# A change to a kernel

A Trainium2 kernel in raw Bass. Each change is traced through the code before it is run; then its result is given, and at the end why.

## The inputs

From the reference program:

~~~python
kernel_name = 'mk_gnn_ffn_d1_gnn_r32_2bf8f6'
~~~

The reference program's inputs, by name, type and shape:

~~~text
x: float32 [50000, 768]
src: int32 [25000]
dst: int32 [25000]
L0_gnn_W: float32 [64, 64]
L0_gnn_attn_l: float32 [1, 12, 64]
L0_gnn_attn_r: float32 [1, 12, 64]
L0_gnn_W_res: float32 [64, 64]
L0_ffn_moe0_W1: float32 [768, 96]
L0_ffn_moe0_b1: float32 [96]
L0_ffn_moe0_W2: float32 [96, 768]
L0_ffn_moe0_b2: float32 [768]
L0_ffn_A1_W: float32 [5, 768, 96]
L0_ffn_A1_b: float32 [5, 96]
L0_ffn_A2_W: float32 [5, 96, 768]
L0_ffn_A2_b: float32 [5, 768]
L0_ffn_G_W: float32 [6, 768, 2]
L0_ffn_mids: int32 [64]
~~~

## The kernel

This version passes the check below. Parts that the changes do not touch are left out, as marked.

~~~python
import numpy as np
import concourse.bass as bass
from concourse import mybir
from contextlib import ExitStack
N_NODES = 50000
N_EDGES = 25000
D = 768
HEADS = 12
DH = D // HEADS
HID = 96
NCLS = 6
NEXP = 5
P = 128
NC = D // P
HC = P // DH
PAIR = 2
RING = 4
U = PAIR * RING
NT = -(-N_NODES // (P * U)) * U
NP = NT * P
EC = -(-N_EDGES // (P * RING)) * RING
EP = EC * P
PAD_NODE = NP - 1
NO_ROW = 1 << 20
BIG = 1e30
EPS = 1e-5
N_MEMSETS = 7
SLOPE = 0.2
GT0 = [[0, 1, 0, 0, 1, 0], [0, 1, 0, 0, 0, 1], [0, 0, 1, 0, 1, 0],
       [0, 0, 1, 0, 0, 1], [0, 0, 0, 1, 1, 0], [0, 0, 0, 1, 0, 1]]
PAIRS = [[(j - 1, k - 1) for j in range(1, 6) for k in range(1, 6) if j != k and g[j] and g[k]] for g in GT0]
def turns(eng, n, drain):
    yield 0
    yield 1
    with eng.Fori(2, n) as b:
        yield b
    for b in range(drain):
        yield n + b
def settle(eng):
    eng.nop(nofuse=True)
def exists(t, n):
    return not isinstance(t, int) or 0 <= t < n
def at_least(eng, sem, value):
    if not isinstance(value, int) or value > 0:
        eng.wait_ge(sem, value)
def gnn_ffn_kernel(nc, x, edges, dst_next, dst_a, dst_row, dst_first, dst_last,
# ... lines 47 to 50 left out
    ALU = mybir.AluOpType
    ACT = mybir.ActivationFunctionType
    AX = mybir.AxisListType
    ds = bass.ds
    with ExitStack() as ctx:
        def sb(name, shape, dt=f32):
            return ctx.enter_context(nc.sbuf_tensor(name, shape, dt))
        def sem(name):
            return ctx.enter_context(nc.semaphore(name))
        sco_d = nc.dram_tensor("score_scratch", [HEADS, 2, EP], f32).ap()
        sta_d = nc.dram_tensor("stat_scratch", [4, EP], f32).ap()
        rec_d = nc.dram_tensor("rec_scratch", [EP, HEADS], f32).ap()
        agg_d = nc.dram_tensor("agg_scratch", [EP, D], f32).ap()
        row_d = nc.dram_tensor("row_scratch", [NP, 1], i32).ap()
        cls_d = nc.dram_tensor("cls_scratch", [NCLS, D], f32).ap()
        x_ring = sb("x_ring", [P, U, D])
        g_ring = sb("g_ring", [P, U, D])
        y_ring = sb("y_ring", [P, U, D])
        n12 = sb("n12", [P, 4, D])
        n1 = n12[:, 0:2, :]
        n2 = n12[:, 2:4, :]
        t1 = sb("t1", [P, 2, D])
        t2 = sb("t2", [P, 2, D])
        o_buf = sb("o_buf", [P, RING, D])
        ident = sb("ident", [P, P])
        wg_bd = sb("wg_bd", [P, P])
# ... lines 77 to 79 left out
        v_sb = sb("v_sb", [P, NC * (2 * HEADS + 2)])
        ones = sb("ones", [P, P])
        sv = sb("sv", [P, 2 * HEADS])
        w1_sb = sb("w1_sb", [P, NC, HID])
        b1_sb = sb("b1_sb", [HID, 1])
        w2_sb = sb("w2_sb", [HID + 1, D])
        w2_hi = sb("w2_hi", [HID + 1, D], f32r)
        w2_lo = sb("w2_lo", [HID + 1, D], f32r)
        h_sb = sb("h_sb", [HID, 2, P])
        h_hi = sb("h_hi", [HID + 1, 2, P], f32r)
        h_lo = sb("h_lo", [HID + 1, 2, P], f32r)
        half = sb("half", [P, 1])
        junk = sb("junk", [P, D])
        e_all = sb("e_all", [P, EC, 4], i32)
        e_slot = sb("e_slot", [P, RING, 4], i32)
        dsta = sb("dsta", [P, EC], i32)
        dstn = sb("dstn", [P, EC], i32)
        dstf = sb("dstf", [P, EC])
        dstbf = sb("dstbf", [P, EC])
        tmp_f = sb("tmp_f", [P, EC])
        last_f = sb("last_f", [P, EC])
        bn_a = sb("bn_a", [P, 2, 2, 2, 6])
        mv_a = sb("mv_a", [P, 2, 4])
        scores = sb("scores", [P, 2 * HEADS, EC])
        mv = sb("mv", [P, 4, EC])
        flat_t2 = t2[:, :, :].rearrange("p a b -> p (a b)")
        mve = flat_t2[:, 0:4 * EC].rearrange("p (n e) -> p n e", n=4)
        std = flat_t2[:, 4 * EC:6 * EC].rearrange("p (n e) -> p n e", n=2)
        sc_row = sb("sc_row", [HEADS, RING, 2 * P])
        rec = n12[:, :, :].rearrange("p a b -> p (a b)")[:, 0:EC * HEADS].rearrange("p (e h) -> p e h", h=HEADS)
        same = sb("same", [P, EC])
        same_n = sb("same_n", [P, EC])
        in_first = junk[:, 0:EC]
        in_last = junk[:, EC:2 * EC]
        pen = junk[:, 2 * EC:3 * EC]
# ... lines 115 to 128 left out
        rec_b = sb("rec_b", [P, RING, HEADS])
        wgt = sb("wgt", [P, 2, HEADS])
# ... lines 131 to 133 left out
        cont_m = sb("cont_m", [P, 2, P])
        nrow = sb("nrow", [P, U], i32)
        has = sb("has", [P, U])
        bn1 = sb("bn1", [P, 2, 2, 6])
        mv1 = sb("mv1", [P, U, 2])
        sum2 = sb("sum2", [P, U])
        nmean2 = sb("nmean2", [P, U])
        ssq2 = sb("ssq2", [P, U])
        ve1 = sb("ve1", [P, U])
        ve2 = sb("ve2", [P, U])
        r1 = sb("r1", [P, U])
        r2 = sb("r2", [P, U])
        nm1 = sb("nm1", [P, U])
# ... lines 147 to 153 left out
        hm = sb("hm", [HID + 1, 2, NEXP, NCLS])
        lg = sb("lg", [NCLS, NCLS, 2])
        gt = sb("gt", [NCLS, 16])
        flat_scores = scores[:, :, :].rearrange("p a b -> p (a b)")
        co = flat_scores[0:NCLS, 0:3 * D].rearrange("p (a c) -> p a c", a=3)
        cls_x = flat_scores[0:NCLS // PAIR, 3 * D:(3 + PAIR) * D].rearrange("p (a c) -> p a c", a=PAIR)
        ps = ctx.enter_context(nc.psum_tensor("ps", [P, 8, 512], f32))
        def pair(n):
            return ps[:, 2 * n:2 * n + 2, :].rearrange("p a b -> p (a b)")[:, 0:D]
        l_const = sem("l_const")
        l_edges = sem("l_edges")
        s_memset = sem("s_memset")
        s_attn = sem("s_attn")
# ... lines 167 to 203 left out
        d_rb = [sem(f"d_rb{u}") for u in range(RING)]
        s_wgt = sem("s_wgt")
        s_msg = sem("s_msg")
# ... lines 207 to 212 left out
        d_x = [sem(f"d_x{u}") for u in range(RING)]
        d_nr = [sem(f"d_nr{u}") for u in range(RING)]
        d_g = [sem(f"d_g{u}") for u in range(RING)]
        d_out = [sem(f"d_out{u}") for u in range(2)]
        s_bn1 = sem("s_bn1")
        s_ag1 = sem("s_ag1")
        s_ve1 = sem("s_ve1")
        s_r1 = sem("s_r1")
        s_nm1 = sem("s_nm1")
        s_n1 = sem("s_n1")
        s_tp1 = sem("s_tp1")
        s_te1 = sem("s_te1")
# ... lines 225 to 227 left out
        s_y = sem("s_y")
# ... lines 229 to 233 left out
        s_n2 = sem("s_n2")
        s_tp2 = sem("s_tp2")
        s_te2 = sem("s_te2")
        s_up = sem("s_up")
        s_h = sem("s_h")
        s_hhi = sem("s_hhi")
        s_hlo = sem("s_hlo")
        s_down = sem("s_down")
        s_o = sem("s_o")
        l_cls = sem("l_cls")
        s_clsx = sem("s_clsx")
        d_clsx = sem("d_clsx")
        l_clsx = sem("l_clsx")
        s_clst = sem("s_clst")
# ... lines 248 to 261 left out
        NCONST = 12
        VW = 2 * HEADS + 2
        OFF = 2 * HEADS
# ... lines 265 to 267 left out
        work = g_ring[:, :, :].rearrange("p a b -> p (a b)")[:, 0:HEADS * EC].rearrange("p (h e) -> p h e", h=HEADS)
        stat_rows = y_ring[:, :, :].rearrange("p a b -> p (a b)")[0:EC // 2, 0:8 * P]\
            .rearrange("c (n i e) -> c n i e", n=4, i=2)
        block = ctx.enter_context(nc.Block())
        @block.sync
        def _(sp):
            sp.dma_start(ident[:], eye).then_inc(l_const, 16)
            sp.dma_start(w_dup[:, 0:DH], w_gnn).then_inc(l_const, 16)
            sp.dma_start(w_dup[:, DH:P], w_gnn).then_inc(l_const, 16)
            sp.dma_start(attn_sb[:], attn).then_inc(l_const, 16)
            sp.dma_start(wg_bd[:], w_gnn_bd).then_inc(l_const, 16)
            sp.dma_start(wr_bd[:], w_res_bd).then_inc(l_const, 16)
            sp.dma_start(w1_sb[:], w1.rearrange("(c p) h -> p c h", p=P)).then_inc(l_const, 16)
            sp.dma_start(b1_sb[:], b1.rearrange("(p a) -> p a", a=1)).then_inc(l_const, 16)
            sp.dma_start(w2_sb[0:HID, :], w2).then_inc(l_const, 16)
            sp.dma_start(w2_sb[HID:HID + 1, :], b2.rearrange("(a c) -> a c", a=1)).then_inc(l_const, 16)
            sp.dma_start(rowi[:, 0, :], dst_first.to_broadcast([HEADS, P])).then_inc(l_const, 16)
            sp.dma_start(rowi[:, 1, :], dst_last.to_broadcast([HEADS, P])).then_inc(l_const, 16)
            sp.dma_start(gw_sb[:], gw.rearrange("(c p) g -> p c g", p=P)).then_inc(l_cls, 16)
# ... lines 287 to 330 left out
            for b in turns(sp, NT // U, 2):
                for u in range(U):
                    t = b * U + u
                    if u % PAIR == 0 and exists(t, NT):
# ... lines 335 to 338 left out
                        sp.dma_start(x_ring[:, u:u + PAIR, :],
                                     x_v[ds(b * RING + j, 1)].rearrange("q p k c -> p (q k) c")).then_inc(d_x[j], 16)
                        at_least(sp, d_g[j], 32 * b)
                        sp.dma_start(nrow[:, u:u + PAIR],
                                     row_v[ds(b * RING + j, 1)].rearrange("q p k -> p (q k)")).then_inc(d_nr[j], 16)
                    to = t - 11
                    if (u - 11) % PAIR == 1 and exists(to, NT):
                        v = (u - 11) % U // PAIR
                        sp.wait_ge(s_o, to + 1)
                        s = v % 2
                        first = isinstance(b, int) and to == 1
                        lo = NCLS // PAIR if first else 0
                        pair_no = (to - 1) // PAIR if isinstance(b, int) else b * RING + (u - 12) // PAIR
                        sp.dma_start(out_v[ds(pair_no, 1), lo:P].rearrange("q p k c -> p (q k) c"),
                                     o_buf[lo:P, PAIR * s:PAIR * s + PAIR, :]).then_inc(d_out[s], 16)
            sp.wait_ge(s_clsx, PAIR)
            sp.dma_start(cls_d.rearrange("(p k) c -> p k c", k=PAIR), cls_x).then_inc(d_clsx, 16)
            sp.wait_ge(d_clsx, 16)
            sp.dma_start(co[:, 0, :], cls_d).then_inc(l_clsx, 16)
            for s in range(2):
                sp.wait_ge(d_out[s], 16 * (NT // U) * 2)
# ... lines 360 to 443 left out
        def _(act):
# ... lines 445 to 461 left out
            for b in turns(act, EC // RING, 0):
                for u in range(RING):
                    c = b * RING + u
                    act.wait_ge(s_wag, c + 1)
                    at_least(act, d_agg[u], 16 * b)
                    nc.scalar.activation(o_buf[:, u, :], pair(2 + u % 2), ACT.Copy).then_inc(s_aggo, 1)
            for b in turns(act, NT // U, 2):
                for u in range(U):
                    t = b * U + u
                    ta = t - 2
                    if exists(ta, NT):
                        act.wait_ge(s_tp1, ta + 1)
                        at_least(act, s_res, ta - 1)
                        nc.scalar.activation(t1[:, u % 2, :], pair(0), ACT.Copy).then_inc(s_te1, 1)
                    tq = t - 4
                    if exists(tq, NT):
                        v = (u - 4) % U
                        act.wait_ge(s_mean2, tq + 1)
                        at_least(act, s_sq2, tq)
                        nc.scalar.activation(junk[:], y_ring[:, v, :], ACT.Square, bias=nmean2[:, v:v + 1],
                                             accum_out=ssq2[:, v:v + 1]).then_inc(s_sq2, 1)
                    tb = t - 7
                    if exists(tb, NT):
                        act.wait_ge(s_tp2, tb + 1)
                        at_least(act, s_up, tb - 1)
                        nc.scalar.activation(t2[:, (u - 7) % 2, :], pair(0), ACT.Copy).then_inc(s_te2, 1)
                        if isinstance(b, int) and tb < PAIR:
                            act.wait_ge(s_te2, tb + 1)
                            nc.scalar.activation(cls_t[:, :, tb:NCLS:PAIR],
                                                 t2[:, (u - 7) % 2, :].rearrange("p (c n) -> p c n", c=NC)
                                                 [:, :, 0:NCLS // PAIR], ACT.Copy).then_inc(s_clst, 1)
                    th = t - 8
                    if exists(th, NT):
                        v = (u - 8) % 2
                        act.wait_ge(s_up, th + 1)
                        at_least(act, s_hlo, th - 1)
                        nc.scalar.activation(h_sb[:, v, :], ps[0:HID, 6 + v, 0:P], ACT.Gelu, bias=b1_sb[:])\
                            .then_inc(s_h, 1)
                        act.wait_ge(s_h, th + 1)
                        at_least(act, s_down, th - 1)
                        nc.scalar.activation(h_hi[0:HID, v, :], h_sb[:, v, :], ACT.Copy).then_inc(s_hhi, 1)
            act.wait_ge(l_cls, 16 * 5)
            act.wait_ge(s_ch, 1)
            for a in range(NEXP):
                nc.scalar.activation(hc[0:HID, a, :], ps[0:HID, 0, a * NCLS:(a + 1) * NCLS], ACT.Gelu,
# ... lines 507 to 510 left out
        def _(pe):
# ... lines 512 to 520 left out
            def transposes(dst, src, done):
                for c in range(NC):
                    last = nc.tensor.transpose(dst[:, c * P:(c + 1) * P], src[:, c * P:(c + 1) * P], ident[:])
                last.then_inc(done, 1)
            def score(dst, src, off, done):
                for c in range(NC):
                    last = nc.tensor.matmul(dst, v_sb[:, OFF * c + off:OFF * c + off + HEADS],
                                            src[:, c * P:(c + 1) * P], start=(c == 0), stop=(c == NC - 1))
                last.then_inc(done, 1)
# ... lines 530 to 589 left out
            for b in turns(pe, NT // U, 2):
                for u in range(U):
                    t = b * U + u
                    ta = t - 2
                    if exists(ta, NT):
                        pe.wait_ge(s_n1, ta + 1)
                        at_least(pe, s_te2, t - 7)
                        if isinstance(b, int) and b == 0:
                            at_least(pe, s_te1, ta)
                        transposes(pair(0), n1[:, u % 2, :], s_tp1)
                    tr = t - 3
                    if exists(tr, NT):
# ... lines 602 to 608 left out
                    tb = t - 7
                    if exists(tb, NT):
                        pe.wait_ge(s_n2, tb + 1)
                        if exists(ta, NT):
                            pe.wait_ge(s_te1, ta + 1)
                        else:
                            pe.wait_ge(s_te2, tb)
                        transposes(pair(0), n2[:, (u - 7) % 2, :], s_tp2)
                    tu = t - 8
                    if exists(tu, NT):
                        v = (u - 8) % 2
                        pe.wait_ge(s_te2, tu + 1)
                        at_least(pe, s_h, tu - 1)
                        for i in range(NC):
                            last = nc.tensor.matmul(ps[0:HID, 6 + v, 0:P], w1_sb[:, i, :],
                                                    t2[:, v, i * P:(i + 1) * P],
                                                    start=(i == 0), stop=(i == NC - 1))
                        last.then_inc(s_up, 1)
                    td = t - 9
                    if exists(td, NT):
                        v = (u - 9) % 2
                        pe.wait_ge(s_hlo, td + 1)
                        at_least(pe, s_o, td)
                        for lo, hi in ((0, 512), (512, D)):
                            for n, (h, w) in enumerate(((h_hi, w2_hi), (h_hi, w2_lo), (h_lo, w2_hi))):
                                last = nc.tensor.matmul(pair(2)[:, lo:hi], h[:, v, :], w[:, lo:hi],
                                                        start=(n == 0), stop=(n == 2))
                        last.then_inc(s_down, 1)
            pe.wait_ge(s_te2, NT)
            pe.wait_ge(l_cls, 16 * 5)
            pe.wait_ge(s_clst, PAIR)
            for a in range(NEXP):
                for i in range(NC):
# ... lines 642 to 657 left out
        def _(dve):
            done = [0]
            def link_up(ins):
                done[0] += 1
                ins.then_inc(s_dve, 1)
                dve.wait_ge(s_dve, done[0])
            V = nc.vector
# ... lines 665 to 681 left out
            dve.wait_ge(s_sv, 1)
            V.tensor_copy(sv[:], ps[:, 1, 0:2 * HEADS]).then_inc(s_v, 1)
            link_up(V.tensor_copy(w2_hi[:], w2_sb[:]))
            link_up(V.tensor_tensor(w2_lo[:], w2_sb[:], w2_hi[:].bitcast(f32), ALU.subtract))
            dve.wait_ge(l_edges, 16 * 3)
            link_up(V.tensor_copy(dstf[:], dsta[:]))
            link_up(V.tensor_copy(dstbf[:], e_all[:, :, 1]))
            link_up(V.tensor_copy(tmp_f[:], dstn[:]))
# ... lines 690 to 761 left out
            def per_edge(row):
                return row[:, None, :].to_broadcast([P, HEADS, EC])
            def per_head(col):
                return col[:, :, None].to_broadcast([P, HEADS, EC])
# ... lines 766 to 776 left out
            def scan(out_, d0, d1, init, op0, op1):
                for h in range(HEADS):
                    last = V.tensor_tensor_scan(out_(h), d0, d1(h), init, op0, op1)
                link_up(last)
            def carries(n, g0, g1, ops):
                link_up(V.tensor_copy(ends[:, 0:HEADS], fwd[:, :, EC - 1]))
                V.tensor_copy(ends[:, HEADS:2 * HEADS], bwd[:, :, 0]).then_inc(s_ends, 1)
                dve.wait_ge(s_endt, n + 1)
                link_up(V.tensor_copy(e_row[:].rearrange("h a b -> h (a b)"), ps[0:HEADS, 6, 0:2 * P]))
                link_up(V.tensor_tensor_scan(s_pad[:, 1:P + 1], g0, e_row[:, 0, :], 0.0, *ops))
                link_up(V.tensor_tensor_scan(q_pad[:, 0:P][:, ::-1], g1[:, ::-1],
                                             e_row[:, 1, ::-1], 0.0, *ops))
# ... lines 789 to 820 left out
            for b in turns(dve, EC // RING, 1):
                for u in range(RING):
# ... lines 823 to 829 left out
                    if exists(cm, EC):
# ... lines 831 to 836 left out
                        V.scalar_tensor_tensor(
                            y_ring[:, w, :].rearrange("p (h d) -> p h d", h=HEADS),
                            g_ring[:, v, :].rearrange("p (h d) -> p h d", h=HEADS), mv[:, 0, ds(cm, 1)],
                            wgt[:, w, :][:, :, None].to_broadcast([P, HEADS, DH]), ALU.subtract, ALU.mult)\
                            .then_inc(s_msg, 1)
                    cw = c - 1
                    if exists(cw, EC):
                        v = (u - 1) % RING
                        dve.wait_ge(d_rb[v], 32 * (b + 1 if u >= 1 else b))
                        at_least(dve, s_msg, cw - 1)
                        V.tensor_scalar(wgt[:, v % 2, :], rec_b[:, v, :], mv[:, 1, ds(cw, 1)], None, ALU.mult)\
                            .then_inc(s_wgt, 1)
                    cr = c - 3
                    if exists(cr, EC):
                        w = (u - 3) % 2
# ... lines 852 to 861 left out
                                    y_ring[:, 3 - w, (i + 1) * P - 1:(i + 1) * P],
                                    pair(w)[:, i * P:(i + 1) * P], ALU.mult, ALU.add)
                        last.then_inc(s_run, 1)
            dve.wait_ge(s_wag, EC)
            for u in range(RING):
                dve.wait_ge(d_agg[u], 16 * (EC // RING))
            for b in turns(dve, NT // U, 2):
                for u in range(U):
                    t = b * U + u
                    if exists(t - 1, NT):
                        v = (u - 1) % U
                        dve.wait_ge(s_r1, t)
                        V.scalar_tensor_tensor(nm1[:, v:v + 1], mv1[:, v, 0:1], -1.0, r1[:, v:v + 1],
                                               ALU.mult, ALU.mult).then_inc(s_nm1, 1)
                    if exists(t - 5, NT):
                        v = (u - 5) % U
                        dve.wait_ge(s_sq2, t - 4)
# ... lines 879 to 882 left out
                        dve.wait_ge(s_r2, t - 5)
                        V.tensor_tensor(nm2[:, v:v + 1], nmean2[:, v:v + 1], r2[:, v:v + 1], ALU.mult)\
                            .then_inc(s_nm2, 1)
                    th = t - 9
                    if exists(th, NT):
                        v = (u - 9) % 2
                        dve.wait_ge(s_hhi, th + 1)
                        at_least(dve, s_down, th - 1)
                        V.tensor_tensor(h_lo[0:HID, v, :], h_sb[:, v, :], h_hi[0:HID, v, :].bitcast(f32),
                                        ALU.subtract).then_inc(s_hlo, 1)
                    td = t - 10
                    if exists(td, NT):
                        v = (u - 10) % U
                        s = v % (2 * PAIR)
                        dve.wait_ge(s_down, td + 1)
                        if s % PAIR == 0:
                            k = v // PAIR
                            turn = b - 1 if u >= 2 else b - 2
                            at_least(dve, d_out[s // PAIR], 16 * (2 * turn + k // 2))
                        V.tensor_tensor(o_buf[:, s, :], y_ring[:, v, :], pair(2), ALU.add).then_inc(s_o, 1)
                    if exists(t, NT):
                        j = u // PAIR
                        if u % PAIR == 0:
                            dve.wait_ge(d_x[j], 16 * b + 16)
                            dve.wait_ge(d_nr[j], 16 * b + 16)
                            at_least(dve, s_add, t - U + PAIR)
                            V.tensor_scalar(has[:, u:u + PAIR], nrow[:, u:u + PAIR], float(EP), None, ALU.is_lt)\
                                .then_inc(s_has, PAIR)
                        for h in range(2):
                            V.bn_stats(bn1[:, u % 2, h, :], x_ring[:, u, h * (D // 2):(h + 1) * (D // 2)])\
                                .then_inc(s_bn1, 1)
                    tr = t - 3
                    vr = (u - 3) % U
                    if exists(tr, NT):
                        if vr % PAIR == 0:
                            n = b + 1 if u >= 3 else b
                            dve.wait_ge(d_g[vr // PAIR], 32 * n)
                            dve.wait_ge(s_has, tr + PAIR)
                        dve.wait_ge(s_res, tr + 1)
                        at_least(dve, s_o, tr - U + 1)
                        V.scalar_tensor_tensor(y_ring[:, vr, :], g_ring[:, vr, :], has[:, vr:vr + 1], pair(1),
                                               ALU.mult, ALU.add).then_inc(s_add, 1)
                    if exists(t, NT):
                        dve.wait_ge(s_bn1, 2 * t + 2)
                        at_least(dve, s_nm1, t - U + 1)
                        settle(dve)
                        V.bn_aggr(mv1[:, u, :], bn1[:, u % 2, :, :].rearrange("p a b -> p (a b)")).then_inc(s_ag1, 1)
                    if exists(tr, NT):
                        dve.wait_ge(s_add, tr + 1)
                        V.scalar_tensor_tensor(y_ring[:, vr, :], y_ring[:, vr, :], 0.0, x_ring[:, vr, :],
                                               ALU.max, ALU.add, accum_out=sum2[:, vr:vr + 1]).then_inc(s_y, 1)
                    if exists(t, NT):
                        dve.wait_ge(s_ag1, t + 1)
                        V.tensor_scalar(ve1[:, u:u + 1], mv1[:, u, 1:2], EPS, None, ALU.add).then_inc(s_ve1, 1)
                    if exists(tr, NT):
                        dve.wait_ge(s_y, tr + 1)
                        V.tensor_scalar(nmean2[:, vr:vr + 1], sum2[:, vr:vr + 1], -1.0 / D, None, ALU.mult)\
                            .then_inc(s_mean2, 1)
                        if isinstance(tr, int) and tr < PAIR:
                            V.tensor_copy(cls_x[:, tr, :], y_ring[0:NCLS // PAIR, vr, :]).then_inc(s_clsx, 1)
            dve.wait_ge(s_chg, NEXP)
            for s in range(2):
                for i in range(NCLS):
# ... lines 946 to 971 left out
def kernel(x, src, dst, L0_gnn_W, L0_gnn_attn_l, L0_gnn_attn_r, L0_gnn_W_res, L0_ffn_moe0_W1, L0_ffn_moe0_b1,
# ... lines 973 to 976 left out
    def rows(a, n, fill):
        a = np.asarray(a)
        return np.concatenate([a, np.full((n - a.shape[0],) + a.shape[1:], fill, a.dtype)])
    def block_diagonal(w):
        out = np.zeros((P, P), w.dtype)
        for i in range(HC):
            out[i * DH:(i + 1) * DH, i * DH:(i + 1) * DH] = w.T
        return out
# ... lines 985 to 1015 left out
    for name, a in arrays.items():
        a = np.ascontiguousarray(a)
        sent[f"in_{name}"] = a
        args.append(nc.dram_tensor(f"in_{name}", a.shape, mybir.dt.from_np(a.dtype), kind="ExternalInput").ap())
    args.append(nc.dram_tensor("out", (NP, D), mybir.dt.float32, kind="ExternalOutput").ap())
# ... lines 1021 to 1024 left out
~~~

## The check

Each version is built for the chip and then run in the instruction-level simulator with its race detector on. The run must end, and the outputs must be finite and agree with the reference within bounds. A version can fail by a data race, a semaphore race, a deadlock, NaN or inf, wrong values, a read of memory that it has not written, or a refusal by the build. The simulator fills memory that was never written with NaN and refuses most reads of bytes that still belong to an earlier tile.

## Change 1, to the kernel above

~~~diff
--- before.py
+++ after.py
@@ -25,6 +25,8 @@
 BIG = 1e30
 EPS = 1e-5
 N_MEMSETS = 7
+CLS_STEP = 5
+STORE = 12
 SLOPE = 0.2
 GT0 = [[0, 1, 0, 0, 1, 0], [0, 1, 0, 0, 0, 1], [0, 0, 1, 0, 1, 0],
        [0, 0, 1, 0, 0, 1], [0, 0, 0, 1, 1, 0], [0, 0, 0, 1, 0, 1]]
@@ -40,6 +42,8 @@
     eng.nop(nofuse=True)
 def exists(t, n):
     return not isinstance(t, int) or 0 <= t < n
+def pair_of(b, u, lag):
+    return b * RING + (u - lag) // PAIR
 def at_least(eng, sem, value):
     if not isinstance(value, int) or value > 0:
         eng.wait_ge(sem, value)
@@ -70,7 +74,10 @@
         n1 = n12[:, 0:2, :]
         n2 = n12[:, 2:4, :]
         t1 = sb("t1", [P, 2, D])
-        t2 = sb("t2", [P, 2, D])
+        area_at = nc.sbuf_base
+        area = sb("area", [P, 4 * PAIR * D])
+        t2_hi = nc.alloc_sbuf_tensor_at("t2_hi", [P, 2, NC, PAIR * P], f32r, offset=area_at)
+        t2_lo = nc.alloc_sbuf_tensor_at("t2_lo", [P, 2, NC, PAIR * P], f32r, offset=area_at + 2 * PAIR * D * 4)
         o_buf = sb("o_buf", [P, RING, D])
         ident = sb("ident", [P, P])
         wg_bd = sb("wg_bd", [P, P])
@@ -80,35 +87,36 @@
         v_sb = sb("v_sb", [P, NC * (2 * HEADS + 2)])
         ones = sb("ones", [P, P])
         sv = sb("sv", [P, 2 * HEADS])
-        w1_sb = sb("w1_sb", [P, NC, HID])
+        w1_hi = sb("w1_hi", [P, NC, HID], f32r)
+        w1_lo = sb("w1_lo", [P, NC, HID], f32r)
         b1_sb = sb("b1_sb", [HID, 1])
         w2_sb = sb("w2_sb", [HID + 1, D])
         w2_hi = sb("w2_hi", [HID + 1, D], f32r)
         w2_lo = sb("w2_lo", [HID + 1, D], f32r)
-        h_sb = sb("h_sb", [HID, 2, P])
-        h_hi = sb("h_hi", [HID + 1, 2, P], f32r)
-        h_lo = sb("h_lo", [HID + 1, 2, P], f32r)
+        h_sb = sb("h_sb", [HID, 2, PAIR * P])
+        h_hi = sb("h_hi", [HID + 1, 2, PAIR * P], f32r)
+        h_lo = sb("h_lo", [HID + 1, 2, PAIR * P], f32r)
         half = sb("half", [P, 1])
         junk = sb("junk", [P, D])
         e_all = sb("e_all", [P, EC, 4], i32)
         e_slot = sb("e_slot", [P, RING, 4], i32)
         dsta = sb("dsta", [P, EC], i32)
         dstn = sb("dstn", [P, EC], i32)
-        dstf = sb("dstf", [P, EC])
+        by_edge = o_buf[:, :, :].rearrange("p a b -> p (a b)")[:, 0:5 * EC].rearrange("p (n e) -> p n e", n=5)
+        dstf = by_edge[:, 0, :]
         dstbf = sb("dstbf", [P, EC])
-        tmp_f = sb("tmp_f", [P, EC])
-        last_f = sb("last_f", [P, EC])
+        tmp_f = by_edge[:, 1, :]
+        last_f = by_edge[:, 2, :]
         bn_a = sb("bn_a", [P, 2, 2, 2, 6])
         mv_a = sb("mv_a", [P, 2, 4])
-        scores = sb("scores", [P, 2 * HEADS, EC])
+        scores = area[:, 0:2 * HEADS * EC].rearrange("p (n e) -> p n e", e=EC)
         mv = sb("mv", [P, 4, EC])
-        flat_t2 = t2[:, :, :].rearrange("p a b -> p (a b)")
-        mve = flat_t2[:, 0:4 * EC].rearrange("p (n e) -> p n e", n=4)
-        std = flat_t2[:, 4 * EC:6 * EC].rearrange("p (n e) -> p n e", n=2)
+        mve = area[:, 2 * HEADS * EC:(2 * HEADS + 4) * EC].rearrange("p (n e) -> p n e", n=4)
+        std = area[:, (2 * HEADS + 4) * EC:(2 * HEADS + 6) * EC].rearrange("p (n e) -> p n e", n=2)
         sc_row = sb("sc_row", [HEADS, RING, 2 * P])
         rec = n12[:, :, :].rearrange("p a b -> p (a b)")[:, 0:EC * HEADS].rearrange("p (e h) -> p e h", h=HEADS)
-        same = sb("same", [P, EC])
-        same_n = sb("same_n", [P, EC])
+        same = by_edge[:, 3, :]
+        same_n = by_edge[:, 4, :]
         in_first = junk[:, 0:EC]
         in_last = junk[:, EC:2 * EC]
         pen = junk[:, 2 * EC:3 * EC]
@@ -134,8 +142,9 @@
         cont_m = sb("cont_m", [P, 2, P])
         nrow = sb("nrow", [P, U], i32)
         has = sb("has", [P, U])
-        bn1 = sb("bn1", [P, 2, 2, 6])
-        mv1 = sb("mv1", [P, U, 2])
+        sum1 = sb("sum1", [P, U])
+        nmean1 = sb("nmean1", [P, U])
+        ssq1 = sb("ssq1", [P, U])
         sum2 = sb("sum2", [P, U])
         nmean2 = sb("nmean2", [P, U])
         ssq2 = sb("ssq2", [P, U])
@@ -154,12 +163,13 @@
         hm = sb("hm", [HID + 1, 2, NEXP, NCLS])
         lg = sb("lg", [NCLS, NCLS, 2])
         gt = sb("gt", [NCLS, 16])
-        flat_scores = scores[:, :, :].rearrange("p a b -> p (a b)")
-        co = flat_scores[0:NCLS, 0:3 * D].rearrange("p (a c) -> p a c", a=3)
-        cls_x = flat_scores[0:NCLS // PAIR, 3 * D:(3 + PAIR) * D].rearrange("p (a c) -> p a c", a=PAIR)
+        co = n12[0:NCLS, 0:3, :]
+        squares = e_all[:, :, :].rearrange("p a b -> p (a b)")[:, 0:D].bitcast(f32)
         ps = ctx.enter_context(nc.psum_tensor("ps", [P, 8, 512], f32))
         def pair(n):
             return ps[:, 2 * n:2 * n + 2, :].rearrange("p a b -> p (a b)")[:, 0:D]
+        def hidden(n):
+            return ps[0:HID, 1 + 2 * n, 512 - PAIR * P:512]
         l_const = sem("l_const")
         l_edges = sem("l_edges")
         s_memset = sem("s_memset")
@@ -214,8 +224,9 @@
         d_nr = [sem(f"d_nr{u}") for u in range(RING)]
         d_g = [sem(f"d_g{u}") for u in range(RING)]
         d_out = [sem(f"d_out{u}") for u in range(2)]
-        s_bn1 = sem("s_bn1")
-        s_ag1 = sem("s_ag1")
+        s_sum1 = sem("s_sum1")
+        s_mean1 = sem("s_mean1")
+        s_sq1 = sem("s_sq1")
         s_ve1 = sem("s_ve1")
         s_r1 = sem("s_r1")
         s_nm1 = sem("s_nm1")
@@ -234,6 +245,7 @@
         s_n2 = sem("s_n2")
         s_tp2 = sem("s_tp2")
         s_te2 = sem("s_te2")
+        s_tl2 = sem("s_tl2")
         s_up = sem("s_up")
         s_h = sem("s_h")
         s_hhi = sem("s_hhi")
@@ -241,7 +253,6 @@
         s_down = sem("s_down")
         s_o = sem("s_o")
         l_cls = sem("l_cls")
-        s_clsx = sem("s_clsx")
         d_clsx = sem("d_clsx")
         l_clsx = sem("l_clsx")
         s_clst = sem("s_clst")
@@ -268,6 +279,7 @@
         work = g_ring[:, :, :].rearrange("p a b -> p (a b)")[:, 0:HEADS * EC].rearrange("p (h e) -> p h e", h=HEADS)
         stat_rows = y_ring[:, :, :].rearrange("p a b -> p (a b)")[0:EC // 2, 0:8 * P]\
             .rearrange("c (n i e) -> c n i e", n=4, i=2)
+        w1_raw = y_ring[:, 0, 0:NC * HID].rearrange("p (c h) -> p c h", c=NC)
         block = ctx.enter_context(nc.Block())
         @block.sync
         def _(sp):
@@ -277,7 +289,7 @@
             sp.dma_start(attn_sb[:], attn).then_inc(l_const, 16)
             sp.dma_start(wg_bd[:], w_gnn_bd).then_inc(l_const, 16)
             sp.dma_start(wr_bd[:], w_res_bd).then_inc(l_const, 16)
-            sp.dma_start(w1_sb[:], w1.rearrange("(c p) h -> p c h", p=P)).then_inc(l_const, 16)
+            sp.dma_start(w1_raw, w1.rearrange("(c p) h -> p c h", p=P)).then_inc(l_const, 16)
             sp.dma_start(b1_sb[:], b1.rearrange("(p a) -> p a", a=1)).then_inc(l_const, 16)
             sp.dma_start(w2_sb[0:HID, :], w2).then_inc(l_const, 16)
             sp.dma_start(w2_sb[HID:HID + 1, :], b2.rearrange("(a c) -> a c", a=1)).then_inc(l_const, 16)
@@ -341,18 +353,21 @@
                         at_least(sp, d_g[j], 32 * b)
                         sp.dma_start(nrow[:, u:u + PAIR],
                                      row_v[ds(b * RING + j, 1)].rearrange("q p k -> p (q k)")).then_inc(d_nr[j], 16)
-                    to = t - 11
-                    if (u - 11) % PAIR == 1 and exists(to, NT):
-                        v = (u - 11) % U // PAIR
+                    if isinstance(b, int) and t == CLS_STEP:
+                        sp.wait_ge(s_y, PAIR)
+                        sp.dma_start(cls_d.rearrange("(p k) c -> p k c", k=PAIR), y_ring[0:NCLS // PAIR, 0:PAIR, :])\
+                            .then_inc(d_clsx, 16)
+                    to = t - STORE
+                    if (u - STORE) % PAIR == 1 and exists(to, NT):
+                        v = (u - STORE) % U // PAIR
                         sp.wait_ge(s_o, to + 1)
                         s = v % 2
                         first = isinstance(b, int) and to == 1
                         lo = NCLS // PAIR if first else 0
-                        pair_no = (to - 1) // PAIR if isinstance(b, int) else b * RING + (u - 12) // PAIR
+                        pair_no = (to - 1) // PAIR if isinstance(b, int) else b * RING + (u - STORE - 1) // PAIR
                         sp.dma_start(out_v[ds(pair_no, 1), lo:P].rearrange("q p k c -> p (q k) c"),
                                      o_buf[lo:P, PAIR * s:PAIR * s + PAIR, :]).then_inc(d_out[s], 16)
-            sp.wait_ge(s_clsx, PAIR)
-            sp.dma_start(cls_d.rearrange("(p k) c -> p k c", k=PAIR), cls_x).then_inc(d_clsx, 16)
+            sp.wait_ge(s_tp2, NT)
             sp.wait_ge(d_clsx, 16)
             sp.dma_start(co[:, 0, :], cls_d).then_inc(l_clsx, 16)
             for s in range(2):
@@ -468,6 +483,13 @@
             for b in turns(act, NT // U, 2):
                 for u in range(U):
                     t = b * U + u
+                    if exists(t, NT):
+                        if u % PAIR == 0:
+                            act.wait_ge(d_x[u // PAIR], 16 * b + 16)
+                        at_least(act, s_sq1, t)
+                        at_least(act, s_nm1, t - U + 1)
+                        nc.scalar.activation(junk[:], x_ring[:, u, :], ACT.Copy, accum_out=sum1[:, u:u + 1])\
+                            .then_inc(s_sum1, 1)
                     ta = t - 2
                     if exists(ta, NT):
                         act.wait_ge(s_tp1, ta + 1)
@@ -478,28 +500,36 @@
                         v = (u - 4) % U
                         act.wait_ge(s_mean2, tq + 1)
                         at_least(act, s_sq2, tq)
-                        nc.scalar.activation(junk[:], y_ring[:, v, :], ACT.Square, bias=nmean2[:, v:v + 1],
+                        nc.scalar.activation(squares, y_ring[:, v, :], ACT.Square, bias=nmean2[:, v:v + 1],
                                              accum_out=ssq2[:, v:v + 1]).then_inc(s_sq2, 1)
+                    if exists(t, NT):
+                        act.wait_ge(s_mean1, t + 1)
+                        act.wait_ge(s_sum1, t + 1)
+                        nc.scalar.activation(junk[:], x_ring[:, u, :], ACT.Square, bias=nmean1[:, u:u + 1],
+                                             accum_out=ssq1[:, u:u + 1]).then_inc(s_sq1, 1)
                     tb = t - 7
                     if exists(tb, NT):
+                        k = (u - 7) % PAIR
+                        q = (u - 7) // PAIR % 2
                         act.wait_ge(s_tp2, tb + 1)
-                        at_least(act, s_up, tb - 1)
-                        nc.scalar.activation(t2[:, (u - 7) % 2, :], pair(0), ACT.Copy).then_inc(s_te2, 1)
+                        if k == 0:
+                            at_least(act, s_up, pair_of(b, u, 7) - 1)
+                        nc.scalar.activation(t2_hi[:, q, :, k * P:(k + 1) * P],
+                                             pair(3).rearrange("p (c n) -> p c n", c=NC), ACT.Copy).then_inc(s_te2, 1)
                         if isinstance(b, int) and tb < PAIR:
-                            act.wait_ge(s_te2, tb + 1)
                             nc.scalar.activation(cls_t[:, :, tb:NCLS:PAIR],
-                                                 t2[:, (u - 7) % 2, :].rearrange("p (c n) -> p c n", c=NC)
+                                                 pair(3).rearrange("p (c n) -> p c n", c=NC)
                                                  [:, :, 0:NCLS // PAIR], ACT.Copy).then_inc(s_clst, 1)
-                    th = t - 8
-                    if exists(th, NT):
-                        v = (u - 8) % 2
-                        act.wait_ge(s_up, th + 1)
-                        at_least(act, s_hlo, th - 1)
-                        nc.scalar.activation(h_sb[:, v, :], ps[0:HID, 6 + v, 0:P], ACT.Gelu, bias=b1_sb[:])\
-                            .then_inc(s_h, 1)
-                        act.wait_ge(s_h, th + 1)
-                        at_least(act, s_down, th - 1)
-                        nc.scalar.activation(h_hi[0:HID, v, :], h_sb[:, v, :], ACT.Copy).then_inc(s_hhi, 1)
+                    th = t - 9
+                    if (u - 9) % PAIR == 0 and exists(th, NT):
+                        q = (u - 9) // PAIR % 2
+                        n = pair_of(b, u, 9)
+                        act.wait_ge(s_up, n + 1)
+                        at_least(act, s_hlo, n - 1)
+                        nc.scalar.activation(h_sb[:, q, :], hidden(q), ACT.Gelu, bias=b1_sb[:]).then_inc(s_h, 1)
+                        act.wait_ge(s_h, n + 1)
+                        at_least(act, s_down, PAIR * n - PAIR)
+                        nc.scalar.activation(h_hi[0:HID, q, :], h_sb[:, q, :], ACT.Copy).then_inc(s_hhi, 1)
             act.wait_ge(l_cls, 16 * 5)
             act.wait_ge(s_ch, 1)
             for a in range(NEXP):
@@ -593,9 +623,7 @@
                     ta = t - 2
                     if exists(ta, NT):
                         pe.wait_ge(s_n1, ta + 1)
-                        at_least(pe, s_te2, t - 7)
-                        if isinstance(b, int) and b == 0:
-                            at_least(pe, s_te1, ta)
+                        at_least(pe, s_te1, ta)
                         transposes(pair(0), n1[:, u % 2, :], s_tp1)
                     tr = t - 3
                     if exists(tr, NT):
@@ -609,32 +637,36 @@
                     tb = t - 7
                     if exists(tb, NT):
                         pe.wait_ge(s_n2, tb + 1)
-                        if exists(ta, NT):
-                            pe.wait_ge(s_te1, ta + 1)
-                        else:
-                            pe.wait_ge(s_te2, tb)
-                        transposes(pair(0), n2[:, (u - 7) % 2, :], s_tp2)
-                    tu = t - 8
-                    if exists(tu, NT):
-                        v = (u - 8) % 2
-                        pe.wait_ge(s_te2, tu + 1)
-                        at_least(pe, s_h, tu - 1)
-                        for i in range(NC):
-                            last = nc.tensor.matmul(ps[0:HID, 6 + v, 0:P], w1_sb[:, i, :],
-                                                    t2[:, v, i * P:(i + 1) * P],
-                                                    start=(i == 0), stop=(i == NC - 1))
-                        last.then_inc(s_up, 1)
-                    td = t - 9
+                        at_least(pe, s_te2, tb)
+                        at_least(pe, s_tl2, tb)
+                        if isinstance(b, int) and 0 < tb <= PAIR:
+                            pe.wait_ge(s_clst, tb)
+                        transposes(pair(3), n2[:, (u - 7) % 2, :], s_tp2)
+                    td = t - 10
                     if exists(td, NT):
-                        v = (u - 9) % 2
-                        pe.wait_ge(s_hlo, td + 1)
+                        q = (u - 10) // PAIR % 2
+                        cols = slice((u % PAIR) * P, (u % PAIR + 1) * P)
+                        if u % PAIR == 0:
+                            pe.wait_ge(s_hlo, pair_of(b, u, 10) + 1)
                         at_least(pe, s_o, td)
                         for lo, hi in ((0, 512), (512, D)):
                             for n, (h, w) in enumerate(((h_hi, w2_hi), (h_hi, w2_lo), (h_lo, w2_hi))):
-                                last = nc.tensor.matmul(pair(2)[:, lo:hi], h[:, v, :], w[:, lo:hi],
+                                last = nc.tensor.matmul(pair(2)[:, lo:hi], h[:, q, cols], w[:, lo:hi],
                                                         start=(n == 0), stop=(n == 2))
                         last.then_inc(s_down, 1)
-            pe.wait_ge(s_te2, NT)
+                    tu = t - 9
+                    if (u - 9) % PAIR == 0 and exists(tu, NT):
+                        q = (u - 9) // PAIR % 2
+                        n = pair_of(b, u, 9)
+                        pe.wait_ge(s_tl2, PAIR * n + PAIR)
+                        at_least(pe, s_h, n - 1)
+                        for k, (w, h) in enumerate(((w1_hi, t2_hi), (w1_lo, t2_hi), (w1_hi, t2_lo))):
+                            for i in range(NC):
+                                last = nc.tensor.matmul(hidden(q), w[:, i, :], h[:, q, i, :],
+                                                        start=(k == 0 and i == 0), stop=(k == 2 and i == NC - 1))
+                        last.then_inc(s_up, 1)
+            pe.wait_ge(s_h, NT // PAIR)
+            pe.wait_ge(s_te1, NT)
             pe.wait_ge(l_cls, 16 * 5)
             pe.wait_ge(s_clst, PAIR)
             for a in range(NEXP):
@@ -683,6 +715,8 @@
             V.tensor_copy(sv[:], ps[:, 1, 0:2 * HEADS]).then_inc(s_v, 1)
             link_up(V.tensor_copy(w2_hi[:], w2_sb[:]))
             link_up(V.tensor_tensor(w2_lo[:], w2_sb[:], w2_hi[:].bitcast(f32), ALU.subtract))
+            link_up(V.tensor_copy(w1_hi[:], w1_raw))
+            link_up(V.tensor_tensor(w1_lo[:], w1_raw, w1_hi[:].bitcast(f32), ALU.subtract))
             dve.wait_ge(l_edges, 16 * 3)
             link_up(V.tensor_copy(dstf[:], dsta[:]))
             link_up(V.tensor_copy(dstbf[:], e_all[:, :, 1]))
@@ -839,13 +873,6 @@
                             g_ring[:, v, :].rearrange("p (h d) -> p h d", h=HEADS), mv[:, 0, ds(cm, 1)],
                             wgt[:, w, :][:, :, None].to_broadcast([P, HEADS, DH]), ALU.subtract, ALU.mult)\
                             .then_inc(s_msg, 1)
-                    cw = c - 1
-                    if exists(cw, EC):
-                        v = (u - 1) % RING
-                        dve.wait_ge(d_rb[v], 32 * (b + 1 if u >= 1 else b))
-                        at_least(dve, s_msg, cw - 1)
-                        V.tensor_scalar(wgt[:, v % 2, :], rec_b[:, v, :], mv[:, 1, ds(cw, 1)], None, ALU.mult)\
-                            .then_inc(s_wgt, 1)
                     cr = c - 3
                     if exists(cr, EC):
                         w = (u - 3) % 2
@@ -862,6 +889,13 @@
                                     y_ring[:, 3 - w, (i + 1) * P - 1:(i + 1) * P],
                                     pair(w)[:, i * P:(i + 1) * P], ALU.mult, ALU.add)
                         last.then_inc(s_run, 1)
+                    cw = c - 1
+                    if exists(cw, EC):
+                        v = (u - 1) % RING
+                        dve.wait_ge(d_rb[v], 32 * (b + 1 if u >= 1 else b))
+                        at_least(dve, s_msg, cw - 1)
+                        V.tensor_scalar(wgt[:, v % 2, :], rec_b[:, v, :], mv[:, 1, ds(cw, 1)], None, ALU.mult)\
+                            .then_inc(s_wgt, 1)
             dve.wait_ge(s_wag, EC)
             for u in range(RING):
                 dve.wait_ge(d_agg[u], 16 * (EC // RING))
@@ -871,8 +905,8 @@
                     if exists(t - 1, NT):
                         v = (u - 1) % U
                         dve.wait_ge(s_r1, t)
-                        V.scalar_tensor_tensor(nm1[:, v:v + 1], mv1[:, v, 0:1], -1.0, r1[:, v:v + 1],
-                                               ALU.mult, ALU.mult).then_inc(s_nm1, 1)
+                        V.tensor_tensor(nm1[:, v:v + 1], nmean1[:, v:v + 1], r1[:, v:v + 1], ALU.mult)\
+                            .then_inc(s_nm1, 1)
                     if exists(t - 5, NT):
                         v = (u - 5) % U
                         dve.wait_ge(s_sq2, t - 4)
@@ -883,34 +917,43 @@
                         dve.wait_ge(s_r2, t - 5)
                         V.tensor_tensor(nm2[:, v:v + 1], nmean2[:, v:v + 1], r2[:, v:v + 1], ALU.mult)\
                             .then_inc(s_nm2, 1)
-                    th = t - 9
-                    if exists(th, NT):
-                        v = (u - 9) % 2
-                        dve.wait_ge(s_hhi, th + 1)
-                        at_least(dve, s_down, th - 1)
-                        V.tensor_tensor(h_lo[0:HID, v, :], h_sb[:, v, :], h_hi[0:HID, v, :].bitcast(f32),
+                    th = t - 10
+                    if (u - 10) % PAIR == 0 and exists(th, NT):
+                        q = (u - 10) // PAIR % 2
+                        n = pair_of(b, u, 10)
+                        dve.wait_ge(s_hhi, n + 1)
+                        at_least(dve, s_down, PAIR * n - PAIR)
+                        V.tensor_tensor(h_lo[0:HID, q, :], h_sb[:, q, :], h_hi[0:HID, q, :].bitcast(f32),
                                         ALU.subtract).then_inc(s_hlo, 1)
-                    td = t - 10
+                    td = t - 11
                     if exists(td, NT):
-                        v = (u - 10) % U
+                        v = (u - 11) % U
                         s = v % (2 * PAIR)
                         dve.wait_ge(s_down, td + 1)
                         if s % PAIR == 0:
                             k = v // PAIR
-                            turn = b - 1 if u >= 2 else b - 2
+                            turn = b - 1 if u >= 3 else b - 2
                             at_least(dve, d_out[s // PAIR], 16 * (2 * turn + k // 2))
                         V.tensor_tensor(o_buf[:, s, :], y_ring[:, v, :], pair(2), ALU.add).then_inc(s_o, 1)
+                    tl = t - 8
+                    if exists(tl, NT):
+                        k = u % PAIR
+                        q = (u - 8) // PAIR % 2
+                        dve.wait_ge(s_te2, tl + 1)
+                        if k == 0:
+                            at_least(dve, s_up, pair_of(b, u, 8) - 1)
+                        V.tensor_tensor(t2_lo[:, q, :, k * P:(k + 1) * P], pair(3).rearrange("p (c n) -> p c n", c=NC),
+                                        t2_hi[:, q, :, k * P:(k + 1) * P].bitcast(f32), ALU.subtract).then_inc(s_tl2, 1)
                     if exists(t, NT):
                         j = u // PAIR
                         if u % PAIR == 0:
-                            dve.wait_ge(d_x[j], 16 * b + 16)
                             dve.wait_ge(d_nr[j], 16 * b + 16)
                             at_least(dve, s_add, t - U + PAIR)
                             V.tensor_scalar(has[:, u:u + PAIR], nrow[:, u:u + PAIR], float(EP), None, ALU.is_lt)\
                                 .then_inc(s_has, PAIR)
-                        for h in range(2):
-                            V.bn_stats(bn1[:, u % 2, h, :], x_ring[:, u, h * (D // 2):(h + 1) * (D // 2)])\
-                                .then_inc(s_bn1, 1)
+                        dve.wait_ge(s_sum1, t + 1)
+                        V.tensor_scalar(nmean1[:, u:u + 1], sum1[:, u:u + 1], -1.0 / D, None, ALU.mult)\
+                            .then_inc(s_mean1, 1)
                     tr = t - 3
                     vr = (u - 3) % U
                     if exists(tr, NT):
@@ -920,26 +963,22 @@
                             dve.wait_ge(s_has, tr + PAIR)
                         dve.wait_ge(s_res, tr + 1)
                         at_least(dve, s_o, tr - U + 1)
+                        if isinstance(b, int) and U <= tr < U + PAIR:
+                            dve.wait_ge(d_clsx, 16)
                         V.scalar_tensor_tensor(y_ring[:, vr, :], g_ring[:, vr, :], has[:, vr:vr + 1], pair(1),
                                                ALU.mult, ALU.add).then_inc(s_add, 1)
-                    if exists(t, NT):
-                        dve.wait_ge(s_bn1, 2 * t + 2)
-                        at_least(dve, s_nm1, t - U + 1)
-                        settle(dve)
-                        V.bn_aggr(mv1[:, u, :], bn1[:, u % 2, :, :].rearrange("p a b -> p (a b)")).then_inc(s_ag1, 1)
                     if exists(tr, NT):
                         dve.wait_ge(s_add, tr + 1)
                         V.scalar_tensor_tensor(y_ring[:, vr, :], y_ring[:, vr, :], 0.0, x_ring[:, vr, :],
                                                ALU.max, ALU.add, accum_out=sum2[:, vr:vr + 1]).then_inc(s_y, 1)
                     if exists(t, NT):
-                        dve.wait_ge(s_ag1, t + 1)
-                        V.tensor_scalar(ve1[:, u:u + 1], mv1[:, u, 1:2], EPS, None, ALU.add).then_inc(s_ve1, 1)
+                        dve.wait_ge(s_sq1, t + 1)
+                        V.tensor_scalar(ve1[:, u:u + 1], ssq1[:, u:u + 1], 1.0 / D, EPS, ALU.mult, ALU.add)\
+                            .then_inc(s_ve1, 1)
                     if exists(tr, NT):
                         dve.wait_ge(s_y, tr + 1)
                         V.tensor_scalar(nmean2[:, vr:vr + 1], sum2[:, vr:vr + 1], -1.0 / D, None, ALU.mult)\
                             .then_inc(s_mean2, 1)
-                        if isinstance(tr, int) and tr < PAIR:
-                            V.tensor_copy(cls_x[:, tr, :], y_ring[0:NCLS // PAIR, vr, :]).then_inc(s_clsx, 1)
             dve.wait_ge(s_chg, NEXP)
             for s in range(2):
                 for i in range(NCLS):
~~~

### Trace

1. Hunks in order:
- Constants CLS_STEP=5 and STORE=12, and `pair_of`.
- `t2` becomes `area` with aliases `t2_hi` and `t2_lo`; `scores`, `mve` and `std` move into `area`.
- `w1_sb` becomes `w1_hi`/`w1_lo`, with raw data in `y_ring`; the h buffers hold 256 columns.
- Five per-edge rows move into `o_buf`.
- bn1/mv1 become sum1/nmean1/ssq1; `co` moves to n12 and `squares` to e_all.
- `hidden(n)` sits in PSUM banks 1 and 3, columns 256:512.
- SP stores at lag 12 and sends the class rows from `y_ring` at t=5.
- ACT gains two x passes, te2 reads pair(3), and Gelu works on pairs.
- PE puts n2 transposes in banks 6-7 and moves the up matmul to the step's end.
- DVE gains the w1 split, tl2 and mean1, and moves `cw` after `cr`.

2. Sizes. EC=196, NT=392. `scores`, `mve` and `std` take 30*196=5880 of 6144 words in `area`. `t2_hi` is 2*6*256*4=12288 bytes, exactly the `2 * PAIR * D * 4` offset of `t2_lo`. `by_edge` needs 980 of 3072 words, `squares` 768 of 784. Net SBUF growth is about +1008 bytes; the total cannot be formed.

3. Is `w1_raw` written before it is read? Its DMA keeps its place among the `l_const` loads. The DVE reads follow the w2 splits, which need the same loads. Whether an earlier phase writes `y_ring` too soon lies in lines left out. Nothing printed contradicts the order.

4. Does the statistics chain close? At t=0 ACT writes sum1, DVE waits `s_sum1 >= 1` and writes nmean1, ACT waits `s_mean1 >= 1` and writes ssq1, and DVE waits `s_sq1 >= 1` for ve1. At t=8 ACT reuses slot 0 after `at_least(act, s_nm1, t - U + 1)`, that is 1, which follows ve1(0). `junk` alternates under `s_sq1` and `s_sum1`. Closed.

5. Class rows. At t=5 SP waits `s_y >= 2`, met by DVE at t=4. `y_ring` slots 0 and 1 are rewritten at tr=8 and 9, so t=11 and 12 in turn b=1, an int, where `dve.wait_ge(d_clsx, 16)` holds DVE. `co` overwrites n12 after `s_tp2 >= 392`; on PE's in-order matmuls this also covers the last n1 read.

6. Can the queues deadlock at a middle step t?
- PE's n2 transposes need tl2(t-8), DVE step t, which needs te2(t-8), ACT step t-1.
- PE's down(t-10) needs hlo, DVE step t, which needs Gelu of ACT step t-1.
- PE's up (t odd) needs `s_tl2 >= t-7`, again DVE step t; ACT's Gelu at t needs that up.
- DVE's add needs s_res of PE step t, issued before those.
- ACT's sq1(t) needs mean1(t), which DVE issues before its add.
No cycle appears.

7. Ring reuse. For pair p, te2 and tl2 wait `s_up >= p-1`, so pair p-2 has been consumed. `h_hi` and `h_lo` wait `s_down >= 2p-2`. The o_buf turn test changed to u >= 3: with td=t-11, u=3 gives td=8(b-1), so `b - 1` is right. The last store, to=391, falls at t=403, inside 408.

8. PSUM layout. `pair(0)` covers bank 0 and columns 0:256 of bank 1. `hidden(0)` is columns 256:512 of bank 1 on partitions 0-95. `pair(1)` covers bank 2 and half of bank 3; `hidden(1)` takes the other half. Addresses are disjoint but banks and quadrants are shared. PE's groups are issued whole, one after another, so a start flag clears no open group in the printed lines. Accumulated values survive.

9. Are accesses by two engines to one shared bank ordered? Take t=9, q=0. PE ends step 9 with the up matmuls into `hidden(0)`, bank 1. ACT then runs `nc.scalar.activation(h_sb[:, q, :], hidden(q), ACT.Gelu, ...)`, reading bank 1. PE's step 10 begins with `pe.wait_ge(s_n1, 9)` and `at_least(pe, s_te1, 8)`, then transposes into `pair(0)`, bank 1 included. te1(7) is the eighth increment, made at ACT step 9 before the Gelu. n1(8) needs nm1(8), whose printed chain (sq1(8), ve1(8), r1) also does not need that Gelu. No printed wait on `s_h` stands between them, so PE may write bank 1 while ACT reads it.

10. The reverse at t=9: ACT's te1(7) reads `pair(0)` while PE goes on to `hidden(0)`. PE waits `s_tl2 >= 2`, met by tl2(1) from te2(1) of ACT step 8. te1(7) belongs to ACT step 9, so it is unordered with the up matmul.

11. Bank 3 at t=11, q=1: up waits `s_tl2 >= 4`, which DVE step 11 gives before its `scalar_tensor_tensor(... pair(1) ...)` of tr=8. PE may write bank 3 while DVE reads bank 3. The removed layout had the up output alone in banks 6 and 7.

12. The class copy reads pair(3) on ACT after te2, while DVE's tl2, released by s_te2, reads the same banks: two readers with no order. The Trainium skill's PSUM page says any two engines in one bank and 32-partition quadrant collide at disjoint columns too, reads against reads included, with an error and wrong data, and asks for guarding by bank.

13. Other places: moving `cw` behind `cr` keeps `at_least(dve, s_msg, cw - 1)`, and the tail's `s_h` and `s_te1` waits cover only the end of the loop. The f32r operands follow the pattern of h_hi/h_lo.

14. Weighing: data flow, counts and queue order hold. What stays open is unordered sharing of banks 1, 3 and 6-7 by PE, ACT and DVE, recurring each pair. The first pairing is the class-row read near t=8, then bank 1 near t=9. The forecast is a PSUM bank conflict; the doubt is whether the check judges by bank or by bytes, since the bytes never overlap.

Verdict before the run: it fails with a data race (chance of passing: 42 in 100).

### Result

The version failed with a data race.

~~~text
PsumBankConflict: PSUM bank conflict (core 0): DVE READ(ps) and the earlier Activation READ(ps) both use PSUM bank 6, partitions 0-31, and nothing orders them: the earlier instruction is Activation instruction #621 and engine DVE is only synchronized with Activation instructions through #620.
Prior Instruction I-1465 : ACT Activation out=[dt.float32@cls_t_set:[[36, 128], [2, 18]]] in=[dt.float32@ps_set+3072:[[4096, 128], [128, 6], [1, 3]], 0, 1, 0] func=ActivationFunctionType.Copy  update:S[s_clst]++1
Current Instruction I-4671 : DVE TensorTensor wait:S[s_te2]>=1 out=[dt.float32r@t2_lo_50_set:[[3072, 128], [256, 6], [1, 128]]] in=[dt.float32@ps_set+3072:[[4096, 128], [1, 768]], dt.float32@t2_hi_49_set:[[3072, 128], [256, 6], [1, 128]]] op=AluOpType.subtract  update:S[s_tl2]++1
~~~

## Trying a fix

Step 12 found it: Activation #621, I-1465, is the `cls_t` copy, and DVE I-4671 waits only `s_te2`. DVE must wait `s_clst`. Steps 9 to 11 name the same slip in banks 1 and 3, needing `s_te1`, `s_add` and `s_h` waits on PE.

~~~diff
--- before.py
+++ after.py
@@ -622,4 +622,6 @@
                     t = b * U + u
                     ta = t - 2
+                    if u % PAIR == 0 and exists(t - 10, NT):
+                        at_least(pe, s_h, pair_of(b, u, 10) + 1)
                     if exists(ta, NT):
                         pe.wait_ge(s_n1, ta + 1)
@@ -660,4 +662,8 @@
                         n = pair_of(b, u, 9)
                         pe.wait_ge(s_tl2, PAIR * n + PAIR)
+                        if q == 0:
+                            pe.wait_ge(s_te1, ta + 1 if exists(ta, NT) else NT)
+                        else:
+                            pe.wait_ge(s_add, tr + 1 if exists(tr, NT) else NT)
                         at_least(pe, s_h, n - 1)
                         for k, (w, h) in enumerate(((w1_hi, t2_hi), (w1_lo, t2_hi), (w1_hi, t2_lo))):
@@ -941,4 +947,6 @@
                         q = (u - 8) // PAIR % 2
                         dve.wait_ge(s_te2, tl + 1)
+                        if isinstance(b, int) and tl < PAIR:
+                            dve.wait_ge(s_clst, tl + 1)
                         if k == 0:
                             at_least(dve, s_up, pair_of(b, u, 8) - 1)
~~~

The class copy now precedes `t2_lo`. Each `hidden` write follows the last read of its bank, and the next step's PE writes follow the Gelu, which also orders DVE's `pair(1)` read through `s_res`. Counts stop at NT and NT // PAIR in the drain. The added waits point at work that needs no later PE step, so no cycle shows. Left-out lines and the class tail could still hide a second fault; passing is likelier than not. Chance of passing: 75 in 100.

The patched version passed the check.

The run confirms that the reported fault is gone and that the added counts end without a deadlock; the patched version was not run on a chip. The `s_clst` wait cures the class-copy fault. The waits for banks 1 and 3 were not tested alone, so the run does not show which of them are needed. That the `s_h` wait orders DVE's `pair(1)` read through `s_res` also rests on PE lines that are left out. They give up overlap of PE with the Gelu: after a `hidden(1)` matmul the `s_h` wait also holds the `pair(0)` transposes, which share no bank with it.

## Why change 1 failed

The deciding rule is in the message and in the Trainium skill's PSUM page: two engines in one bank and quadrant at once collide, ScalarE read with VectorE read included, giving an error and mostly wrong data. The kernel before the change was safe here because its class copy read `t2` in SBUF and DVE had no reader of that PSUM tile. A chip would be harmed whenever the two reads overlap, which can happen because `s_te2` may release DVE just as ACT starts the class copy.

The trace in hindsight. The forecast was right, and step 12 decided it. The message answers the doubt of step 14: it names a bank and partitions, and it counts a read against a read.

Step 14 is false in "banks 1, 3 and 6-7 by PE, ACT and DVE, recurring each pair". The class copy runs only for `tb < PAIR`, two tiles in all; `hidden(0)` and `hidden(1)` put banks 1 and 3 to use on alternate pairs. Step 14 is also false in "the bytes never overlap": the class copy reads three columns of each 128-column block of `pair(3)` and `tl2` reads all of `pair(3)`, so the two reads that were reported share bytes.

No run reported the conflicts in banks 1 and 3 of steps 9 to 11. Step 9 leans on the left-out writer of `n1`. The patched version orders both banks with its `s_te1`, `s_add` and `s_h` waits, but no run had the class-copy wait without them.

To carry over. When a change gives a second engine an access to a PSUM bank, check that some order, in either direction, stands between it and each access of the other engine to the same bank and quadrant; two readers need one too. A semaphore raised before the first engine's last access there does not order that access.
